# A change to a kernel

A Trainium2 kernel in raw Bass. Each change is traced through the code before it is run; then its result is given, and at the end why.

## The inputs

The reference program's inputs, by name, type and shape:

~~~text
L0_attn_x: float32 [2, 2048, 256]
L0_attn_qkv_w: float32 [256, 768]
L0_attn_qkv_b: float32 [768]
L0_attn_out_w: float32 [256, 256]
L0_attn_out_b: float32 [256]
L0_ffn_g1: float32 [256]
L0_ffn_be1: float32 [256]
L0_ffn_mix_w: float32 [256, 256]
L0_ffn_mix_b: float32 [256]
L0_ffn_g2: float32 [256]
L0_ffn_be2: float32 [256]
L0_ffn_router_w: float32 [256, 8]
L0_ffn_w1: float32 [8, 256, 1024]
L0_ffn_b1: float32 [8, 1024]
L0_ffn_w2: float32 [8, 1024, 256]
L0_ffn_b2: float32 [8, 256]
~~~

## The kernel

This version passes the check below. Parts that the changes do not touch are left out, as marked.

~~~python
import concourse.bass as bass
from concourse import mybir
from contextlib import ExitStack
F32 = mybir.dt.float32
BF16 = mybir.dt.bfloat16
I32 = mybir.dt.int32
U32 = mybir.dt.uint32
ALU = mybir.AluOpType
ACT = mybir.ActivationFunctionType
AX = mybir.AxisListType
B, S, D = 2, 2048, 256
H, HD = 16, 16
E, F = 8, 1024
P = 128
BH = B * H
T = B * S
NT = T // P
KT = S // P
QC = S // 512
KC = D // P
GT = 4
GROUPS = NT // GT
# ... lines 23 to 30 left out
UNITS = H // QUAD
REGION = T + P
ROW = D + 2
TILES = 71
EARLY = 36
EARLY_GROUPS = GROUPS - 2
SLOT_TILES = 6
class Mem:
    def __init__(self, nc, stack):
        self.nc, self.stack = nc, stack
    def sb(self, name, shape, dtype):
        return self.stack.enter_context(self.nc.sbuf_tensor(name, shape, dtype))
    def ps(self, name, shape, dtype=F32):
        return self.stack.enter_context(self.nc.psum_tensor(name, shape, dtype))
    def sem(self, name):
        return self.stack.enter_context(self.nc.semaphore(name))
class Chain:
    def __init__(self, engine, sem, base=0):
        self.engine, self.sem, self.base, self.n = engine, sem, base, 0
    def then(self, instruction):
        instruction.then_inc(self.sem, 1)
        self.n += 1
        self.engine.wait_ge(self.sem, self.base + self.n)
def constants(nc, dram, keep):
    with ExitStack() as stack:
# ... lines 56 to 61 left out
        loaded = m.sem("co_loaded")
        turned = m.sem("co_turned")
        with nc.Block() as block:
            @block.sync
            def _(sp):
                sp.wait_ge(zeroed, 1)
                sp.dma_start(b_in[0:lines, :], dram["b1"].rearrange("e (c p) -> (e c) p", p=P)
                             ).then_inc(loaded, 16)
            @block.tensor
            def _(pe):
                pe.wait_ge(filled, 4)
                pe.wait_ge(loaded, 16)
                nc.tensor.transpose(p_b[:, :], b_in[:, :], keep["identity"][:, :]).then_inc(turned, 1)
            @block.vector
            def _(dve):
                nc.vector.memset(b_in[:, :], 0.0).then_inc(zeroed, 1)
                dve.wait_ge(turned, 1)
                nc.vector.tensor_copy(keep["b1"][:, :, :].rearrange("p e c -> p (e c)"), p_b[:, 0:lines])
            @block.gpsimd
            def _(pool):
                for tile in (keep["identity"], keep["identity16"]):
                    nc.gpsimd.memset(tile[:, :], 0.0).then_inc(filled, 1)
                pool.wait_ge(filled, 2)
                for tile in (keep["identity"], keep["identity16"]):
                    nc.gpsimd.affine_select(out=tile[:, :], in_=tile[:, :], compare_op=ALU.not_equal, fill=1.0,
                                            base=0, pattern=[[-1, P]], channel_multiplier=1).then_inc(filled, 1)
def project(nc, dram, keep, hi_all, squares, key_sum, select):
    with ExitStack() as stack:
# ... lines 90 to 97 left out
        x_in = m.sb("x_in", [P, 2, GT, D], F32)
# ... lines 99 to 105 left out
        loaded_x = [m.sem(f"pj_loaded_x{i}") for i in range(2)]
# ... lines 107 to 120 left out
        stored = [m.sem(f"pj_stored{i}") for i in range(4)]
        x_rows = dram["x"].rearrange("b s c -> (b s) c")
        identity, v_all = keep["identity"], keep["v_all"]
        with nc.Block() as block:
            def store_parts(sp, b, c):
                for ft in range(4):
# ... lines 127 to 129 left out
                    sp.dma_start(dram["qk"][ft // 2][0, rows, cols], hi_all[:, ft, bass.ds(b * S + c * 512, 512)]
                                 ).then_inc(stored[ft], 16)
                    sp.dma_start(dram["qk"][ft // 2][1:, rows, cols].rearrange("t r n -> r t n"), lower[:, ft, :, :]
                                 ).then_inc(stored[ft], 16)
            @block.sync
            def _(sp):
                sp.dma_start(raw[:, 0:KC, :], dram["qkv_w"].rearrange("(s p) n -> p s n", p=P)).then_inc(loaded_w, 16)
                sp.dma_start(raw[:, KC, :], dram["qkv_b"].partition_broadcast(P)).then_inc(loaded_w, 16)
                sp.dma_start(trig[:, :, :, :].rearrange("p t h j -> p (t h j)"),
                             dram["trig"].partition_broadcast(P)).then_inc(loaded_w, 16)
                sp.sem_inc(x_turned, 4)
                for i in range(4):
                    sp.sem_inc(stored[i], 32)
                def load_x(u, g):
                    sp.dma_start(x_in[:, u, :, :], x_rows[bass.ds(g * 512, 512), :].rearrange("(a p) n -> p a n", p=P)
                                 ).then_inc(loaded_x[u], 16)
                load_x(0, 0)
                with sp.Fori(0, B) as b:
                    for c in range(QC):
                        sp.wait_ge(x_turned, b * (2 * QC) + 2 * c + 4)
                        load_x((c + 1) % 2, b * QC + c + 1 if c < QC - 1 else b * -QC + QC)
                        if c == 0:
                            continue
                        store_parts(sp, b, c - 1)
                    store_parts(sp, b, QC - 1)
                for i in range(4):
                    sp.wait_ge(stored[i], 32 * (GROUPS + 1))
            @block.vector
            def _(dve):
# ... lines 159 to 207 left out
            def _(act):
                act.sem_inc(xT_ready[0], 1)
                act.wait_ge(bias_ready, 1)
                def copy_xT(u, g):
                    act.wait_ge(x_turned, g * 2 + 1 + 4)
                    nc.scalar.activation(xT[:, u, 0, :], p_x[0][:, :], ACT.Identity).then_inc(xT_ready[0], 1)
                copy_xT(0, 0)
                with act.Fori(0, B) as b:
                    for c in range(QC):
                        for ft in range(5):
                            if ft < 4:
# ... lines 219 to 221 left out
                                total = key_sum[:, ft - 2, bass.ds(b * QC + c, 1)] if ft >= 2 else None
                                nc.scalar.activation(hi, p_qk[ft][:, :], ACT.Identity, bias=bias_qk[:, ft:ft + 1],
                                                     accum_out=total).then_inc(hi_ready, 1)
                            if ft > 0:
                                at = b * (4 * QC) + 4 * c + ft - 1
                                act.wait_ge(rest_ready, at + 1 + 4)
                                act.wait_ge(stored[ft - 1], b * (32 * QC) + 32 * c + 32)
# ... lines 229 to 232 left out
            def _(pool):
# ... lines 234 to 256 left out
            def _(pe):
# ... lines 258 to 261 left out
                def turn_x(u, pairs, g):
                    pe.wait_ge(loaded_x[u], pairs * 16 + 16)
# ... lines 264 to 293 left out
def load_head(engine, dram, bh, q_rows, k_rows, loaded):
    for n, (part_q, part_k) in enumerate(zip(Q_ORDER, K_ORDER)):
        rows = slice(n * HD, (n + 1) * HD)
        engine.dma_start(q_rows[rows, :], dram["qk"][0][part_q, bass.ds(bh * HD, HD), :]).then_inc(loaded, 16)
        engine.dma_start(k_rows[rows, :], dram["qk"][1][part_k, bass.ds(bh * HD, HD), :]).then_inc(loaded, 16)
def maxima(nc, dram, keep):
    with ExitStack() as stack:
# ... lines 301 to 310 left out
        loaded = m.sem("mx_loaded")
# ... lines 312 to 317 left out
        stored = m.sem("mx_stored")
        p_turn = p_s[0][:, 0:P // 2].bitcast(BF16)
        with nc.Block() as block:
            @block.sync
            def _(sp):
                wide = sp.value_load(keep["wide"][0:1, 0:1], min_val=0, max_val=P)
                with sp.If(wide > 0):
                    sp.sem_inc(stored, 16)
                    sp.sem_inc(parts_turned, 1)
                    with sp.Fori(0, BH) as bh:
                        sp.wait_ge(parts_turned, bh + 1)
                        load_head(sp, dram, bh, q_rows, k_rows, loaded)
                        sp.wait_ge(row_ready, bh + 1)
                        sp.dma_start(dram["negmax"][bass.ds(bh, 1), :, :].rearrange("o t (a n) -> (o t a) n", n=P),
                                     turned[:, :]).then_inc(stored, 16)
                    sp.wait_ge(stored, 16 * (BH + 1))
            @block.tensor
            def _(pe):
                wide = pe.value_load(keep["wide"][0:1, 0:1], min_val=0, max_val=P)
                with pe.If(wide > 0):
                    with pe.Fori(0, BH) as bh:
                        pe.wait_ge(loaded, (bh + 1) * (16 * 12))
                        for qt in range(KT):
                            if qt >= 2:
                                pe.wait_ge(reduced, bh * KT + qt - 1)
                            for c in range(QC):
                                last = nc.tensor.matmul(p_s[qt % 2][:, c * 512:(c + 1) * 512],
                                                        q_rows[0:ROWS, qt * P:(qt + 1) * P],
                                                        k_rows[0:ROWS, c * 512:(c + 1) * 512], start=True, stop=True)
                            last.then_inc(scored, 1)
                        pe.wait_ge(parts_ready, bh + 1)
                        nc.tensor.transpose(p_turn, columns[:, :],
                                            keep["identity16"][:, :]).then_inc(parts_turned, 1)
                        pe.wait_ge(row_ready, bh + 1)
            @block.vector
            def _(dve):
                wide = dve.value_load(keep["wide"][0:1, 0:1], min_val=0, max_val=P)
                with dve.If(wide > 0):
                    nc.vector.memset(columns[:, :], 0.0)
                    with dve.Fori(0, BH) as bh:
                        steps = Chain(dve, split, bh * 4)
                        for qt in range(KT):
                            dve.wait_ge(scored, bh * KT + qt + 1)
                            nc.vector.tensor_reduce(negmax[:, qt:qt + 1], p_s[qt % 2][:, :], AX.X, ALU.max, negate=True
                                                    ).then_inc(reduced, 1)
                        dve.wait_ge(reduced, bh * KT + KT)
                        dve.wait_ge(parts_turned, bh + 1)
                        steps.then(nc.vector.tensor_copy(parts[:, 0, :], negmax[:, :]))
                        steps.then(nc.vector.tensor_tensor(rest1[:, :], negmax[:, :], parts[:, 0, :], ALU.subtract))
                        steps.then(nc.vector.tensor_copy(parts[:, 1, :], rest1[:, :]))
                        steps.then(nc.vector.tensor_tensor(rest2[:, :], rest1[:, :], parts[:, 1, :], ALU.subtract))
                        nc.vector.tensor_copy(parts[:, 2, :], rest2[:, :]).then_inc(parts_ready, 1)
                        dve.wait_ge(parts_turned, bh + 2)
                        dve.wait_ge(stored, bh * 16 + 16)
                        nc.vector.tensor_copy(turned[:, :], p_turn[0:PARTS * KT, :]).then_inc(row_ready, 1)
def bounds(nc, dram, keep, hi_all, squares, key_sum, select):
    with ExitStack() as stack:
# ... lines 375 to 388 left out
        step = m.sem("bd_step")
# ... lines 390 to 398 left out
        stored = m.sem("bd_stored")
        with nc.Block() as block:
            @block.gpsimd
            def _(pool):
                nc.gpsimd.memset(zeros[:, :].bitcast(U32), 0).then_inc(zeroed, 1)
            @block.sync
            def _(sp):
                load_k(sp, dram, keep, 0, 0)
                sp.wait_ge(zeroed, 1)
                sp.dma_start(dram["negmax"][:, 1:, :].rearrange("h t n -> h (t n)"), zeros[:, :]).then_inc(stored, 16)
                sp.wait_ge(mid_ready, 1)
                for b in range(B):
                    sp.dma_start(dram["negmax"][b * H:(b + 1) * H, 0, :], negmid[32 * b:32 * b + H, :]
                                 ).then_inc(stored, 16)
                sp.wait_ge(stored, 16 * (1 + B))
            @block.tensor
            def _(pe):
                def per_head(dst, b, weights, moving, sem):
                    for c in range(QC):
                        tok = slice(b * S + c * 512, b * S + (c + 1) * 512)
                        for kc in range(KC):
                            last = nc.tensor.matmul(dst[32 * b:32 * b + 32, c * 512:(c + 1) * 512],
                                                    weights(kc, b), moving(kc, tok),
                                                    start=(kc == 0), stop=(kc == KC - 1))
                    last.then_inc(sem, 1)
                for b in range(B):
                    per_head(p_k, b, lambda kc, b: select[:, kc, :], lambda kc, t: squares[:, 2 + kc, t], k_normed)
                for b in range(B):
                    per_head(p_q, b, lambda kc, b: select[:, kc, :], lambda kc, t: squares[:, kc, t], q_normed)
                pe.wait_ge(longest_ready, 1)
                pe.wait_ge(mean_ready, 1)
                for b in range(B):
                    per_head(p_k, b, lambda kc, b: key_mean[:, kc, b, :], lambda kc, t: hi_all[:, kc, t], averaged)
                pe.wait_ge(narrow_ready, 1)
                nc.tensor.matmul(p_q[:, 0:1], ones[:, :], narrow[:, :], start=True, stop=True).then_inc(counted, 1)
            @block.scalar
            def _(act):
                act.wait_ge(longest_ready, 1)
                act.wait_ge(q_normed, B)
                nc.scalar.activation(bound[:, :], p_q[0:R, :], ACT.Sqrt, scale=longest[:, 0:1]
                                     ).then_inc(bound_ready, 1)
            @block.vector
            def _(dve):
# ... lines 442 to 453 left out
                dve.wait_ge(k_normed, B)
                v.tensor_reduce(longest[:, :], p_k[0:R, :], AX.X, ALU.max).then_inc(longest_ready, 1)
                dve.wait_ge(bound_ready, 1)
                dve.wait_ge(averaged, B)
# ... lines 458 to 465 left out
def inverse_root(dve, steps, out, var, w):
    v, half, y = dve, w["half"], out
# ... lines 468 to 470 left out
    for _ in range(2):
# ... lines 472 to 478 left out
ROOT_STEPS = 2 + 2 * 3 + 4
LN_SCALE_STEPS = 1 + 3 + ROOT_STEPS + 1
LN_STEPS = LN_SCALE_STEPS + 1
def norm_stats(dve, inp, w, tiles):
    for a in tiles:
        last = dve.bn_stats(w["stats"][:, a, :], inp[:, a, :])
    return last
# ... lines 486 to 488 left out
def norm_factors(dve, steps, w):
    stats = w["stats"]
    dve.tensor_tensor(w["mean2"], stats[:, :, 1], stats[:, :, 4], ALU.add)
    dve.scalar_tensor_tensor(w["var"], stats[:, :, 2], D * EPS, stats[:, :, 5], ALU.add, ALU.add)
    steps.then(dve.tensor_tensor(w["apart"], stats[:, :, 1], stats[:, :, 4], ALU.subtract))
    steps.then(dve.scalar_tensor_tensor(w["apart"], w["apart"], 0.25, w["apart"], ALU.mult, ALU.mult))
    steps.then(dve.scalar_tensor_tensor(w["var"], w["var"], 1.0 / D, w["apart"], ALU.mult, ALU.add))
    inverse_root(dve, steps, w["rstd"], w["var"], w)
    steps.then(dve.scalar_tensor_tensor(w["shift"], w["mean2"], -0.5, w["rstd"], ALU.mult, ALU.mult))
def layer_norm(dve, steps, out, inp, w):
    norm_scale(dve, steps, inp, w)
    for a in range(GT):
        last = dve.tensor_scalar(out[:, a, :], inp[:, a, :], w["rstd"][:, a:a + 1], w["shift"][:, a:a + 1],
                                 ALU.mult, ALU.add)
    steps.then(last)
def norm_scratch(m, name, tiles=GT):
    w = {"stats": m.sb(name + "_stats", [P, tiles, 6], F32),
         "bits": m.sb(name + "_bits", [P, tiles], I32)}
    for n in ("var", "apart", "mean2", "rstd", "shift", "half", "t"):
        w[n] = m.sb(f"{name}_{n}", [P, tiles], F32)
    return {n: t[tuple(slice(None) for _ in t.shape)] for n, t in w.items()}
# ... lines 510 to 514 left out
def attend_route_experts(nc, dram, keep):
# ... lines 516 to 522 left out
    FIRST = (2, 0, 1)
    JOBS = 10
    OUT_AT = {14: (0, 0), 16: (0, 2), 18: (1, 0), 20: (1, 2)}
    NORM_AT = {48: 0, 52: 1}
# ... lines 527 to 533 stand in the diff
        k_rows = keep["k_rows"]
        probs_at = BH * KT * HD
        q_at = probs_at + RING * PAIR * 512
        probs = keep["w2_place"][:, probs_at:q_at].rearrange("p (r n) -> p r n", r=RING)
# ... lines 538 to 549 left out
        rows = {n: m.sb("rt_" + n, [P, D], F32) for n in ("out_b", "g1", "be1", "mix_b", "g2", "be2")}
        x_in = m.sb("rt_x_in", [P, GT, D], F32)
        x1 = m.sb("rt_x1", [P, GT, D], F32)
        norm1 = m.sb("rt_norm1", [P, GT, D], F32)
        total = m.sb("rt_total", [P, GT, D], F32)
# ... lines 555 to 557 left out
        w = norm_scratch(m, "rt_ln")
# ... lines 559 to 586 left out
        W1_RING = 3
        XR = SLOT_TILES
        room = keep["place"]
        at_quad, at_v, at_probs = 2 * S, 2 * S * UNITS, 2 * S * UNITS + probs_at
# ... lines 591 to 618 left out
        loaded_x = m.sem("rt_loaded_x")
        constants_ready = m.sem("rt_constants_ready")
        carry_ready = m.sem("rt_carry_ready")
        step = m.sem("rt_step")
        x_biased = m.sem("rt_x_biased")
# ... lines 624 to 627 left out
        kept_stored = m.sem("rt_kept_stored")
# ... lines 629 to 633 left out
        placed = m.sem("rt_placed")
        scattered = m.sem("rt_scattered")
        sent = m.sem("rt_sent")
# ... lines 637 to 642 stand in the diff
        loaded_rows = [m.sem(f"ex_loaded_rows{r}") for r in range(XR)]
        loaded_b2 = m.sem("ex_loaded_b2")
        x_turned = m.sem("ex_x_turned")
# ... lines 646 to 651 left out
        added = m.sem("ex_added")
        x_rows = dram["x"].rearrange("b s c -> (b s) c")
        v_all = keep["v_all"]
        identity = keep["identity"]
        STEPS = 3 * LN_STEPS + 19
        LAST = GROUPS - 1
        EARLY_TURNS, TURNS = EARLY // XR, -(-TILES // XR)
        TAIL_TURNS = 3
        TAIL_AT = {2: (14, 16), 3: (18, 20), 9: (48,), 10: (52,), 11: (56, 58), 12: (60, 62),
                   17: (80,), 18: (84,), 19: (88, 90), 26: (114,)}
        ROUTER_AFTER, SEND_AFTER = 10, 15
        def slot(n):
            return n % RING if n < NB - 2 else n % RING + 2
        def held_before(n):
            earlier = [m for m in range(n) if slot(m) == slot(n)]
            return earlier[-1] if earlier else max(m for m in range(NB) if slot(m) == slot(n)) - NB
# ... lines 668 to 677 left out
        def spread(name):
            return rows[name][:, :].unsqueeze(1).broadcast_to([P, GT, D])
        def first_job(i):
            return (i - 1) * JOBS
        with nc.Block() as block:
            @block.sync
            def _(sp):
# ... lines 685 to 706 left out
                def load_x(i):
                    sp.wait_ge(x_biased, i + 1)
                    sp.dma_start(x_in[:, :, :], x_rows[bass.ds(i * 512, 512), :].rearrange("(a p) n -> p a n", p=P)
                                 ).then_inc(loaded_x, 16)
                def keep_sum(i):
                    sp.wait_ge(kept, i + 2)
                    sp.dma_start(dram["rows_out"][bass.ds(i * 512, 512), :].rearrange("(a p) n -> p a n", p=P),
                                 total[:, :, :]).then_inc(kept_stored, 16)
# ... lines 715 to 746 left out
                def load_rows(i, r):
                    row = sp.value_load(keep["tile_row"][0:1, bass.ds(i, 1)], min_val=0, max_val=E * REGION - P)
                    if not (isinstance(i, int) and i < XR):
                        sp.wait_ge(added, i * 16 - XR * 16 + 16)
                    sp.dma_start(rows_now[:, r, :], dram["rows_in"][bass.ds(row, P), :]).then_inc(loaded_rows[r], 16)
                def load_w1(i, u):
                    e = sp.value_load(keep["tile_expert"][0:1, bass.ds(i, 1)], min_val=0, max_val=E - 1)
                    src = dram["w1"][bass.ds(e, 1), :, :].rearrange("o (s p) n -> p (o s) n", p=P)
                    if not (isinstance(i, int) and i < W1_RING):
                        sp.wait_ge(hidden, i * 2 - W1_RING * 2 + 2)
                    sp.dma_start(w1_now[u][:, :, :], src).then_inc(loaded_w1[u], 16)
# ... lines 758 to 766 left out
                for q in range(UNITS):
                    load_q(1, QC - 1, q, LAST * UNITS + q)
                    repack(LAST * UNITS + q - 2)
                load_x(LAST)
                load_w2(0)
                load_w2(1)
                sp.wait_ge(scored, 2 * NG + LAST * NB + 2 * NG)
                load_w2(2)
                load_w2(3)
                keep_sum(LAST - 1)
                sp.wait_ge(planned, 1)
                sp.wait_ge(v_copied, GROUPS * UNITS)
                load_w1(0, 0)
                load_w1(1, 1)
                sp.wait_ge(scored, 2 * NG + LAST * NB + 3 * NG)
                load_w2(4)
                load_w2(5)
                repack(GROUPS * UNITS - 2)
                sp.wait_ge(sent, EARLY_GROUPS + 1)
                sp.wait_ge(weighed, LAST * NR + 3 * KT + LEAD)
                for r in range(XR):
                    load_rows(r, r)
                sp.wait_ge(scored, 2 * NG + LAST * NB + NB)
                load_w1(2, 2)
                sp.wait_ge(weighed, GROUPS * NR + LEAD)
                sp.dma_start(b2[:, :, :], dram["b2"].partition_broadcast(P)).then_inc(loaded_b2, 16)
                repack(GROUPS * UNITS - 1)
                for r in range(W1_RING, XR):
# ... lines 795 to 817 stand in the diff
                    pool.wait_ge(weighed, unit * KT + KT)
# ... lines 819 to 830 stand in the diff
                                                ).then_inc(total_ready, 1)
                        pool.wait_ge(total_ready, i * 2 + 1)
                        nc.gpsimd.tensor_tensor(total[:, :, :], total[:, :, :], spread("mix_b"), ALU.add
                                                ).then_inc(total_ready, 1)
                        pool.wait_ge(x2_ready, i + 1)
                        nc.gpsimd.tensor_tensor(total[:, :, :], x1[:, :, :], x2[:, :, :], ALU.add
                                                ).then_inc(kept, 1)
                        pool.wait_ge(norm2_ready, i + 1)
                        nc.gpsimd.tensor_tensor(sent_rows[:, 1, :, 0:D], norm1[:, :, :], spread("be2"), ALU.add
# ... lines 840 to 862 left out
                g.iota(pad_home[:, :, :], pattern=[[P, E], [0, 2]], base=2 * T, channel_multiplier=1
# ... lines 864 to 869 left out
                copy_v(0, (0, 0))
                for q in range(1, UNITS):
                    copy_v(q, (0, q))
                copy_v(UNITS, (1 // QC, 0))
                pool.wait_ge(loaded_w, 16 * 9)
                pool.sem_inc(kept, 1)
# ... lines 876 to 891 stand in the diff
                    pool.wait_ge(x_turned, i + 1)
                    nc.gpsimd.tensor_tensor(biased[:, :], b2[:, bass.ds(e, 1), :].rearrange("p o n -> p (o n)"),
                                            rows_now[:, r, D + 1:D + 2].broadcast_to([P, D]), ALU.mult
# ... lines 895 to 899 left out
                    if not (isinstance(i, int) and i == 0):
                        pool.wait_ge(added, i * 16)
                    nc.gpsimd.tensor_tensor(spare_y[:, :], zero_rows[:, 0:1], zero_rows[:, 1:2], ALU.add)
                    nc.gpsimd.indirect_dma_start(
                        out=dram["rows_out"], in_=y[:, u, :], in_offset=None,
                        out_offset=bass.IndirectOffsetOnAxis(ap=rows_now[:, r, D:D + 1].bitcast(U32), axis=0),
                        compute_op=ALU.add
                    ).then_inc(added, 16)
                def send_last(k):
                    if k == 0:
                        pool.wait_ge(placed, LAST + 1)
# ... lines 911 to 918 left out
                for turn in range(TAIL_TURNS + 1):
                    for r in range(XR):
                        i = turn * XR + r
# ... lines 922 to 924 left out
                        if i == SEND_AFTER + GT:
                            pool.wait_ge(scattered, GROUPS * (16 * 2 * GT))
                            pool.sem_inc(sent, 1)
                with pool.Fori(TAIL_TURNS + 1, EARLY_TURNS) as turn:
                    for r in range(XR):
                        finish(turn * XR + r, r)
                pool.wait_ge(planned, 2)
                pool.wait_ge(kept_stored, 16 * (GROUPS + 1))
                with pool.Fori(EARLY_TURNS, TURNS - 1) as turn:
                    for r in range(XR):
                        finish(turn * XR + r, r)
                for i in range((TURNS - 1) * XR, TILES):
                    finish(i, i % XR)
                pool.wait_ge(added, TILES * 16)
            @block.scalar
            def _(act):
                def exponentials(i, routed):
                    for n in range(NB):
                        act.wait_ge(scored, i * NB + scored_before(n) + 2 * NG)
# ... lines 944 to 950 stand in the diff
                    nc.scalar.activation(prob[:, :, :], logit[:, :, :], ACT.Exp).then_inc(router_exp, 1)
                def silu(i, r):
                    u = r % 2
                    e = act.value_load(keep["tile_expert"][0:1, bass.ds(i, 1)], min_val=0, max_val=E - 1)
                    act.wait_ge(y_done, i + 1)
                    for fc in range(FC):
                        if fc % (FC // 2) == 0:
                            act.wait_ge(hidden, i * 2 + 1 + fc // (FC // 2))
                        last = nc.scalar.activation(hT[:, u, fc, :], p_h[u][:, fc, :], ACT.Silu,
                                                    bias=keep["b1"][:, bass.ds(e, 1), fc])
                        if fc % (FC // 2) == FC // 2 - 1:
                            last.then_inc(h_ready, 1)
                def copy_xT(i, r):
                    act.wait_ge(x_turned, i + 1)
                    nc.scalar.activation(xT[:, r % 2, :, :], p_x[:, :, :], ACT.Identity).then_inc(xT_ready, 1)
                def scale_y(i, r):
                    u = r % 2
                    act.wait_ge(y_done, i + 3)
                    if not (isinstance(i, int) and i < 2):
                        act.wait_ge(added, i * 16 - 16)
                    nc.scalar.activation(y[:, u, :], p_y[u][:, :], ACT.Identity, scale=rows_now[:, r, D + 1:D + 2]
                                         ).then_inc(y_scaled, 1)
                def tile(turn, r, left):
                    i = turn * XR + r
                    if left > 1:
                        silu(i + 1, (r + 1) % XR)
                    if left > 3:
                        copy_xT(i + 3, (r + 3) % XR)
                    scale_y(i, r)
                exponentials(0, False)
                for i in range(1, GROUPS):
# ... lines 982 to 989 left out
                for turn in range(TAIL_TURNS):
                    for r in range(XR):
                        tile(turn, r, TILES)
                        if turn * XR + r == ROUTER_AFTER:
                            router(LAST)
                with act.Fori(TAIL_TURNS, EARLY_TURNS - 1) as turn:
                    for r in range(XR):
                        tile(turn, r, TILES)
                act.wait_ge(planned, 2)
                with act.Fori(EARLY_TURNS - 1, TURNS - 1) as turn:
                    for r in range(XR):
# ... lines 1001 to 1006 stand in the diff
                    q, g = n // NG, n % NG
                    if g == 0 or n == 2:
                        pe.wait_ge(loaded_k[q], (i // QC) * (16 * 6) + 16 * (6 if q == 0 else 7))
# ... lines 1010 to 1027 left out
                def turn(src, kc, job):
# ... lines 1029 to 1056 left out
                def route(i, at, job):
                    if at in OUT_AT:
                        half, first = OUT_AT[at]
# ... lines 1060 to 1066 left out
                    elif at in MIX_AT:
                        half, first = MIX_AT[at]
                        return product(mix_w, turned, (2 * half, 2 * half + 1), D, job, (first, first + 1))
                    elif at in SENT_AT:
                        pe.wait_ge(norm2_ready, i + 1)
                        turn(sent_rows[:, 0, :, 0:D], SENT_AT[at], job)
# ... lines 1073 to 1075 left out
                    elif at == COUNT_AT:
# ... lines 1077 to 1080 left out
                def attend(i, routed, is_last, job):
                    for n in range(NB):
# ... lines 1083 to 1090 left out
                        if routed:
                            job = job + route(i - 1, n, job)
                    return job
                pe.sem_inc(o_copied, 1)
                pe.sem_inc(small_read, 1)
                for n in FIRST:
                    score(0, n)
# ... lines 1098 to 1104 stand in the diff
                    if not (isinstance(i, int) and i == 0):
                        pe.wait_ge(xT_ready, i)
                    for kc in range(KC):
                        last = nc.tensor.transpose(p_x[:, kc, :], rows_now[:, r, kc * P:(kc + 1) * P], identity[:, :])
                    last.then_inc(x_turned, 1)
                def hide(turn, r, i):
                    u, slot = r % 2, r % W1_RING
                    pe.wait_ge(xT_ready, i + 1)
                    pe.wait_ge(loaded_w1[slot], turn * (16 * (XR // W1_RING)) + 16 * (r // W1_RING) + 16)
# ... lines 1114 to 1131 left out
                def tile(turn, r, left, between=None):
                    i = turn * XR + r
# ... lines 1134 to 1149 left out
                pe.wait_ge(o_copied, GROUPS * UNITS + 1)
# ... lines 1151 to 1169 left out
            def _(dve):
# ... lines 1171 to 1177 left out
                def copy_out(i, q):
# ... lines 1179 to 1190 left out
                    v.tensor_tensor(o_sb[q % 2][:, :], o_sb[q % 2][:, :], den[:, :], ALU.mult).then_inc(o_normed, 1)
                def route(i, steps, job, beside):
# ... lines 1193 to 1195 left out
                    def add_total(out, half):
                        job.arrived()
                        tiles = slice(2 * half, 2 * half + 2)
                        v.tensor_tensor(out[:, tiles, :], small[:, :].rearrange("p (a n) -> p a n", a=2),
                                        total[:, tiles, :], ALU.add).then_inc(small_read, 1)
                    dve.wait_ge(x_biased, i + 2)
# ... lines 1202 to 1212 left out
                    if not beside:
                        dve.wait_ge(norm1_ready, i + 1)
                        v.tensor_tensor(total[:, :, :], x1[:, :, :], norm1[:, :, :], ALU.add).then_inc(total_ready, 1)
# ... lines 1216 to 1227 left out
                    else:
                        v.tensor_tensor(total[:, :, :], x1[:, :, :], x2[:, :, :], ALU.add).then_inc(kept, 1)
# ... lines 1230 to 1279 left out
                    for n in range(2):
                        last = v.tensor_tensor(picked[:, n, :, :], chosen[:, n, :, :], place[:, :, :], ALU.mult)
# ... lines 1282 to 1288 left out
                v.tensor_scalar(carry[:, :], iota_e[:, :], float(REGION), None, ALU.mult).then_inc(carry_ready, 1)
# ... lines 1290 to 1294 left out
                for i in range(1, LAST):
                    job = Job(first_job(i))
                    steps = Chain(dve, step, (i - 1) * STEPS)
                    copy_out(i - 1, UNITS - 1)
                    route(i - 1, steps, job, True)
                    assert job.n == JOBS and steps.n == STEPS, (job.n, steps.n)
                job = Job(first_job(LAST))
                steps = Chain(dve, step, (LAST - 1) * STEPS)
                copy_out(LAST - 1, UNITS - 1)
                making = Chain(dve, made)
                plan_early(nc, dve, making, carry, keep, scratch, planned)
                route(LAST - 1, steps, job, True)
                job = Job(first_job(GROUPS))
                steps = Chain(dve, step, LAST * STEPS)
# ... lines 1309 to 1314 stand in the diff
    steps.then(v.scalar_tensor_tensor(count[:, :], iota_e[:, :], -float(REGION), carry[:, :], ALU.mult, ALU.add))
    steps.then(v.tensor_scalar(tiles_i[:, :], count[:, :], float(up), None, ALU.add))
    steps.then(v.tensor_scalar(tiles_i[:, :], tiles_i[:, :], 7, None, ALU.logical_shift_right))
    steps.then(v.tensor_copy(tiles[:, :], tiles_i[:, :]))
def running_sum(v, steps, scratch):
    tiles, cum, cum2 = scratch["tiles"], scratch["cum"], scratch["cum2"]
    steps.then(v.tensor_copy(cum[:, :], tiles[:, :]))
# ... lines 1322 to 1332 left out
def add_jumps(v, steps, jump, scratch):
    passed, row, iota_t = scratch["passed"], scratch["row"], scratch["iota_t"]
    steps.then(v.tensor_tensor(passed[:, :, :], passed[:, :, :],
                               jump[:, :].unsqueeze(1).broadcast_to([P, EARLY, E]), ALU.mult))
    steps.then(v.tensor_reduce(row[:, :], passed[:, :, :], AX.X, ALU.add))
    steps.then(v.scalar_tensor_tensor(row[:, :], iota_t[:, :], float(P), row[:, :], ALU.mult, ALU.add))
def plan_early(nc, dve, steps, carry, keep, scratch, planned):
    v = nc.vector
    count, tiles, used, row = (scratch[n] for n in ("count", "tiles", "used", "row"))
# ... lines 1342 to 1344 left out
    steps.then(v.tensor_tensor(used[:, :], tiles[:, :], cum[:, :], ALU.subtract))
    steps.then(v.tensor_scalar(used[:, :], used[:, :], float(EARLY), 0.0, ALU.add, ALU.max))
    steps.then(v.tensor_tensor(used[:, :], used[:, :], tiles[:, :], ALU.min))
    steps.then(v.tensor_scalar(count[:, :], tiles[:, :], -float(P), float(REGION), ALU.mult, ALU.add))
    add_jumps(v, steps, count, scratch)
    v.tensor_copy(keep["tile_row"][:, 0:EARLY], row[:, :]).then_inc(planned, 1)
def plan_rest(nc, dve, steps, carry, keep, scratch, ended, planned):
    v = nc.vector
    count, tiles, used, row = (scratch[n] for n in ("count", "tiles", "used", "row"))
    rest = TILES - EARLY
    v.tensor_copy(keep["ends"][:, :], carry[:, :]).then_inc(ended, 1)
    count_tiles(v, steps, carry, scratch, P - 1)
    steps.then(v.tensor_tensor(tiles[:, :], tiles[:, :], used[:, :], ALU.subtract))
    cum = running_sum(v, steps, scratch)
    find_experts(v, steps, cum, scratch, keep["tile_expert"][:, EARLY:TILES])
    steps.then(v.tensor_tensor(count[:, 0:E - 1], used[:, 1:E], used[:, 0:E - 1], ALU.subtract))
    steps.then(v.tensor_tensor(count[:, 0:E - 1], count[:, 0:E - 1], tiles[:, 0:E - 1], ALU.subtract))
    steps.then(v.tensor_scalar(count[:, E - 1:E], tiles[:, E - 1:E], -1.0, None, ALU.mult))
    steps.then(v.tensor_scalar(count[:, :], count[:, :], float(P), float(REGION), ALU.mult, ALU.add))
    add_jumps(v, steps, count, scratch)
    steps.then(v.scalar_tensor_tensor(row[:, :], used[:, 0:1].broadcast_to([P, EARLY]), float(P), row[:, :],
# ... lines 1366 to 1434 stand in the diff
        keep = {
            "identity": m.sb("identity", [P, P], F32),
            "identity16": m.sb("identity16", [P, P], BF16),
            "ends": m.sb("ends", [P, E], I32),
            "tile_expert": m.sb("tile_expert", [P, TILES], I32),
            "tile_row": m.sb("tile_row", [P, TILES], I32),
# ... lines 1441 to 1451 left out
        with ExitStack() as first:
            f = Mem(nc, first)
            hi_all = keep["w2_place"][:, BH * KT * HD:].bitcast(BF16).rearrange("p (k n) -> p k n", k=4)
            squares = keep["w1_place"][:, 2 * T:4 * T].bitcast(BF16).rearrange("p (k n) -> p k n", k=4)
            key_sum = f.sb("key_sum", [P, KC, GROUPS], F32)
            select = f.sb("select", [P, KC, 32], BF16)
            project(nc, dram, keep, hi_all, squares, key_sum, select)
# ... lines 1459 to 1465 stand in the diff
          'w1': 'L0_ffn_w1', 'b1': 'L0_ffn_b1', 'w2': 'L0_ffn_w2', 'b2': 'L0_ffn_b2'}
def _trig_table():
    import numpy as np
    inv_freq = (1.0 / 10000.0 ** (np.arange(0, HD, 2, dtype=np.float32) / np.float32(HD))).astype(np.float32)
    angle = np.arange(H, dtype=np.float32)[:, None] * inv_freq[None, :]
    return np.stack([np.cos(angle), np.sin(angle)]).astype(np.float32).reshape(-1)
def kernel(**inputs):
# ... lines 1473 to 1477 left out
    arrays, dram = {}, {}
# ... lines 1479 to 1481 left out
    for name, a in arrays.items():
        dram[name[3:]] = nc.dram_tensor(name, a.shape, _mybir.dt.from_np(a.dtype), kind="ExternalInput").ap()
    dram["out"] = nc.dram_tensor("out_0", (B, S, D), F32, kind="ExternalOutput").ap()
    dram["qk"] = [nc.dram_tensor(f"{n}_parts", (PARTS, BH * HD, S), BF16, kind="Internal").ap() for n in "qk"]
    dram["negmax"] = nc.dram_tensor("negmax", (BH, PARTS, S), BF16, kind="Internal").ap()
    dram["rows_in"] = nc.dram_tensor("rows_in", (E * REGION, ROW), F32, kind="Internal").ap()
    dram["rows_out"] = nc.dram_tensor("rows_out", (2 * T + E * P, D), F32, kind="Internal").ap()
    dram["kept"] = nc.dram_tensor("kept", (T, D), F32, kind="Internal").ap()
# ... lines 1490 to 1492 left out
~~~

## The check

Each version is built for the chip and then run in the instruction-level simulator with its race detector on. The run must end, and the outputs must be finite and agree with the reference within bounds. A version can fail by a data race, a semaphore race, a deadlock, NaN or inf, wrong values, a read of memory that it has not written, or a refusal by the build. The simulator fills memory that was never written with NaN and refuses most reads of bytes that still belong to an earlier tile. The race detector takes semaphore waits and drains, with what follows from them, as order. Queue order serves between TensorE's matmuls and transposes, except in the row-tile case below; on another engine it does not order a compute instruction's write after an earlier compute instruction's read, whatever the distance. It also counts as data races, when nothing orders them, two engines on one PSUM bank and 32-partition quadrant, reads included; two matmuls from different row tiles of one tiling mode into one bank and quadrant; and two Pool instructions in which different Q7 cores both read or both write the same 16 partitions, the cores being counted from each operand's start partition. A wait on an engine's compute instruction covers its earlier compute instructions. Most reads of SBUF or PSUM bytes last written under another tensor's name are refused, padding included.

## Change 1, to the kernel above

~~~diff
--- before.py
+++ after.py
@@ -527,7 +527,7 @@
     MIX_AT = {56: (0, 0), 58: (0, 2), 60: (1, 0), 62: (1, 2)}
     SENT_AT = {80: 0, 84: 1}
     ROUTER_AT = {88: 0, 90: 4}
-    COUNT_AT = 114
+    COUNT_AT = 118
     assert NB % RING == 2 and NB % BUFFERS == 2
     with ExitStack() as stack:
         m = Mem(nc, stack)
@@ -637,6 +637,19 @@
         padded = m.sem("rt_padded")
         made = m.sem("rt_made")
         ended = m.sem("rt_ended")
+        PIECES = NT // GT
+        BY_ACT = 3
+        final = room[:, at_quad:at_quad + NT * D].rearrange("p (a n) -> p a n", a=NT)
+        w_final = norm_scratch(m, "cb_ln", NT)
+        loaded_sum = [m.sem(f"cb_loaded{g}") for g in range(PIECES)]
+        step_final = m.sem("cb_step")
+        normed_act = m.sem("cb_normed_act")
+        normed_dve = m.sem("cb_normed_dve")
+        stored = m.sem("cb_stored")
+        sums = dram["rows_out"][0:T, :].rearrange("(p a) n -> p a n", p=P)
+        out_rows = dram["out"].rearrange("b s c -> (b s) c").rearrange("(p a) n -> p a n", p=P)
+        def piece(g):
+            return slice(g * GT, (g + 1) * GT)
         planned = m.sem("ex_planned")
         loaded_w2 = m.sem("ex_loaded_w2")
         loaded_w1 = [m.sem(f"ex_loaded_w1_{u}") for u in range(W1_RING)]
@@ -795,23 +808,41 @@
                     load_w1(r, r % W1_RING)
                 def load_turn(turn, tiles):
                     for r in range(tiles):
+                        load_rows(turn * XR + r, r)
                         load_w1(turn * XR + r, r % W1_RING)
-                        load_rows(turn * XR + r, r)
-                with sp.Fori(1, EARLY_TURNS) as turn:
+                with sp.Fori(1, TAIL_TURNS + 1) as turn:
                     load_turn(turn, XR)
                 keep_sum(LAST)
-                sp.wait_ge(ended, 1)
-                for e in range(E):
+                def pad(e):
                     end = sp.value_load(keep["ends"][0:1, e:e + 1], min_val=0, max_val=E * REGION - P)
                     sp.dma_start(dram["rows_in"][bass.ds(end, P), 0:D], zero_rows[:, :]).then_inc(padded, 16)
                     sp.dma_start(dram["rows_in"][bass.ds(end, P), D:ROW], pad_home[:, e, :].bitcast(F32)
                                  ).then_inc(padded, 16)
+                sp.wait_ge(ended, 1)
+                for turn in range(TAIL_TURNS + 1, EARLY_TURNS):
+                    for r in range(XR):
+                        load_rows(turn * XR + r, r)
+                        load_w1(turn * XR + r, r % W1_RING)
+                        if (turn - TAIL_TURNS - 1) * XR + r < E:
+                            pad((turn - TAIL_TURNS - 1) * XR + r)
                 sp.wait_ge(padded, 32 * E)
                 sp.wait_ge(sent, GROUPS + 1)
                 sp.wait_ge(planned, 2)
                 with sp.Fori(EARLY_TURNS, TURNS - 1) as turn:
                     load_turn(turn, XR)
                 load_turn(TURNS - 1, TILES - (TURNS - 1) * XR)
+                sp.wait_ge(added, TILES * 16)
+                for g in range(PIECES):
+                    sp.dma_start(final[:, piece(g), :], sums[:, piece(g), :]).then_inc(loaded_sum[g], 16)
+                def store(g):
+                    sp.dma_start(out_rows[:, piece(g), :], final[:, piece(g), :]).then_inc(stored, 16)
+                for k in range(PIECES - BY_ACT):
+                    sp.wait_ge(normed_dve, k + 1)
+                    store(BY_ACT + k)
+                    if k % 2 == 0 and k // 2 < BY_ACT:
+                        sp.wait_ge(normed_act, k // 2 + 1)
+                        store(k // 2)
+                sp.wait_ge(stored, 16 * PIECES)
             @block.gpsimd
             def _(pool):
                 def copy_v(unit, heads):
@@ -819,12 +850,12 @@
                     nc.gpsimd.tensor_copy(v_one[heads[1] % 2][:, :, :, 0:HD],
                                           v_all[:, bass.ds(heads[0] * H + heads[1] * QUAD, QUAD), :, :]
                                           ).then_inc(v_copied, 1)
+                def add_bias(i):
+                    pool.wait_ge(loaded_x, i * 16 + 16)
+                    pool.wait_ge(kept_stored, i * 16 + 16)
+                    nc.gpsimd.tensor_tensor(total[:, :, :], x_in[:, :, :], spread("out_b"), ALU.add
+                                            ).then_inc(x_biased, 1)
                 def route(i, q):
-                    if q == 0:
-                        pool.wait_ge(loaded_x, i * 16 + 16)
-                        pool.wait_ge(kept_stored, i * 16 + 16)
-                        nc.gpsimd.tensor_tensor(total[:, :, :], x_in[:, :, :], spread("out_b"), ALU.add
-                                                ).then_inc(x_biased, 1)
                     if q == 1:
                         pool.wait_ge(norm1_ready, i + 1)
                         nc.gpsimd.tensor_tensor(total[:, :, :], x1[:, :, :], norm1[:, :, :], ALU.add
@@ -876,16 +907,14 @@
                 pool.sem_inc(sent, 1)
                 pool.sem_inc(x_biased, 1)
                 pool.sem_inc(kept_stored, 16)
-                for i in range(1, GROUPS - 1):
+                add_bias(0)
+                for i in range(1, GROUPS):
                     for q in range(UNITS):
-                        copy_v(i * UNITS + q + 1, ((i + (q + 1) // UNITS) // QC, (q + 1) % UNITS))
+                        if i < LAST or q + 1 < UNITS:
+                            copy_v(i * UNITS + q + 1, ((i + (q + 1) // UNITS) // QC, (q + 1) % UNITS))
+                        if q == UNITS - 1:
+                            add_bias(i)
                         route(i - 1, q)
-                for q in range(UNITS):
-                    if q + 1 < UNITS:
-                        copy_v(LAST * UNITS + q + 1, (B - 1, q + 1))
-                    else:
-                        route(LAST, 0)
-                    route(LAST - 1, q)
                 def finish(i, r):
                     u = r % 2
                     e = pool.value_load(keep["tile_expert"][0:1, bass.ds(i, 1)], min_val=0, max_val=E - 1)
@@ -944,7 +973,7 @@
                         act.wait_ge(weighed, i * NR + rounds_reading(held_before(n)) + LEAD)
                         nc.scalar.activation(probs[:, slot(n), :], p_s[n % BUFFERS][:, :], ACT.Exp
                                              ).then_inc(exp_done, 1)
-                        if routed and n == 96:
+                        if routed and n == 104:
                             router(i - 1)
                 def router(i):
                     act.wait_ge(shifted, i + 1)
@@ -1001,6 +1030,12 @@
                         tile(turn, r, TILES)
                 for i in range((TURNS - 1) * XR, TILES):
                     tile(TURNS - 1, i % XR, TILES - i)
+                act.wait_ge(step_final, LN_SCALE_STEPS)
+                for a in range(BY_ACT * GT):
+                    last = nc.scalar.activation(final[:, a, :], final[:, a, :], ACT.Identity,
+                                                bias=w_final["shift"][:, a:a + 1], scale=w_final["rstd"][:, a:a + 1])
+                    if a % GT == GT - 1:
+                        last.then_inc(normed_act, 1)
             @block.tensor
             def _(pe):
                 def score(i, n):
@@ -1098,7 +1133,7 @@
                 attend(0, False, False, 0)
                 pe.wait_ge(loaded_w, 16 * 9)
                 pe.wait_ge(constants_ready, 8)
-                with pe.Fori(1, GROUPS - 1) as i:
+                for i in range(1, GROUPS - 1):
                     attend(i, True, False, first_job(i))
                 def turn_x(turn, r, i):
                     pe.wait_ge(loaded_rows[r], turn * 16 + 16)
@@ -1309,6 +1344,18 @@
                 copy_out(LAST, UNITS - 1)
                 route(LAST, steps, job, False)
                 plan_rest(nc, dve, making, carry, keep, scratch, ended, planned)
+                final_steps = Chain(dve, step_final)
+                for g in range(PIECES):
+                    dve.wait_ge(loaded_sum[g], 16)
+                    last = norm_stats(v, final, w_final, range(g * GT, (g + 1) * GT))
+                final_steps.then(last)
+                norm_factors(v, final_steps, w_final)
+                assert final_steps.n == LN_SCALE_STEPS, final_steps.n
+                for a in range(BY_ACT * GT, NT):
+                    last = v.tensor_scalar(final[:, a, :], final[:, a, :], w_final["rstd"][:, a:a + 1],
+                                           w_final["shift"][:, a:a + 1], ALU.mult, ALU.add)
+                    if a % GT == GT - 1:
+                        last.then_inc(normed_dve, 1)
 def count_tiles(v, steps, carry, scratch, up):
     iota_e = scratch["iota_e"]
     count, tiles_i, tiles = scratch["count"], scratch["tiles_i"], scratch["tiles"]
@@ -1366,69 +1413,6 @@
                                       ALU.mult, ALU.add))
     v.tensor_scalar(keep["tile_row"][:, EARLY:TILES], row[:, 0:rest], carry[:, E - 1:E], None, ALU.min
                     ).then_inc(planned, 1)
-def combine(nc, dram):
-    HALF = NT // 2
-    PIECES = NT // GT
-    BY_ACT = (range(0, HALF), range(0, HALF // 2))
-    BY_DVE = (range(0), range(HALF // 2, HALF))
-    with ExitStack() as stack:
-        m = Mem(nc, stack)
-        total = m.sb("cb_total", [P, NT, D], F32)
-        w = [norm_scratch(m, f"cb_ln{half}", HALF) for half in range(2)]
-        loaded = [m.sem(f"cb_loaded{g}") for g in range(PIECES)]
-        step = m.sem("cb_step")
-        normed_act = m.sem("cb_normed_act")
-        normed_dve = m.sem("cb_normed_dve")
-        stored = m.sem("cb_stored")
-        sums = dram["rows_out"][0:T, :].rearrange("(p a) n -> p a n", p=P)
-        out_rows = dram["out"].rearrange("b s c -> (b s) c").rearrange("(p a) n -> p a n", p=P)
-        STEPS = LN_SCALE_STEPS
-        def piece(g):
-            return slice(g * GT, (g + 1) * GT)
-        with nc.Block() as block:
-            @block.sync
-            def _(sp):
-                for g in range(PIECES):
-                    sp.dma_start(total[:, piece(g), :], sums[:, piece(g), :]).then_inc(loaded[g], 16)
-                def store(g):
-                    sp.dma_start(out_rows[:, piece(g), :], total[:, piece(g), :]).then_inc(stored, 16)
-                for g in range(HALF // GT):
-                    sp.wait_ge(normed_act, g + 1)
-                    store(g)
-                for g in range(HALF // GT // 2):
-                    sp.wait_ge(normed_dve, g + 1)
-                    store(HALF // GT + HALF // GT // 2 + g)
-                    sp.wait_ge(normed_act, HALF // GT + g + 1)
-                    store(HALF // GT + g)
-                sp.wait_ge(stored, 16 * PIECES)
-            @block.vector
-            def _(dve):
-                v = nc.vector
-                steps = Chain(dve, step)
-                for half in range(2):
-                    tiles = total[:, half * HALF:(half + 1) * HALF, :]
-                    for g in range(HALF // GT):
-                        dve.wait_ge(loaded[half * HALF // GT + g], 16)
-                        last = norm_stats(v, tiles, w[half], range(g * GT, (g + 1) * GT))
-                    steps.then(last)
-                    norm_factors(v, steps, w[half])
-                    assert steps.n == STEPS * (half + 1), steps.n
-                    for a in BY_DVE[half]:
-                        last = v.tensor_scalar(tiles[:, a, :], tiles[:, a, :], w[half]["rstd"][:, a:a + 1],
-                                               w[half]["shift"][:, a:a + 1], ALU.mult, ALU.add)
-                        if a % GT == GT - 1:
-                            last.then_inc(normed_dve, 1)
-            @block.scalar
-            def _(act):
-                for half in range(2):
-                    tiles = total[:, half * HALF:(half + 1) * HALF, :]
-                    act.wait_ge(step, STEPS * (half + 1))
-                    for a in BY_ACT[half]:
-                        last = nc.scalar.activation(tiles[:, a, :], tiles[:, a, :], ACT.Identity,
-                                                    bias=w[half]["shift"][:, a:a + 1],
-                                                    scale=w[half]["rstd"][:, a:a + 1])
-                        if a % GT == GT - 1:
-                            last.then_inc(normed_act, 1)
 def program(nc, dram):
     with ExitStack() as stack:
         m = Mem(nc, stack)
@@ -1459,7 +1443,6 @@
             bounds(nc, dram, keep, hi_all, squares, key_sum, select)
         maxima(nc, dram, keep)
         attend_route_experts(nc, dram, keep)
-        combine(nc, dram)
 _NAMES = {'x': 'L0_attn_x', 'qkv_w': 'L0_attn_qkv_w', 'qkv_b': 'L0_attn_qkv_b', 'out_w': 'L0_attn_out_w',
           'out_b': 'L0_attn_out_b', 'g1': 'L0_ffn_g1', 'be1': 'L0_ffn_be1', 'mix_w': 'L0_ffn_mix_w',
           'mix_b': 'L0_ffn_mix_b', 'g2': 'L0_ffn_g2', 'be2': 'L0_ffn_be2', 'router_w': 'L0_ffn_router_w',
~~~

### Trace

1. The hunks, in order.
 - `COUNT_AT` goes from 114 to 118.
 - New names inside `attend_route_experts`: `final` over `room[:, at_quad:...]`, `w_final`, `loaded_sum`, `step_final`, `normed_act`, `normed_dve`, `stored`, `sums`, `out_rows`.
 - SP: `load_turn` issues rows before w1. Turns 4 and 5 are unrolled with the pads between them, and the final loads and stores are appended.
 - Pool: the bias add leaves `route(i, 0)` and becomes `add_bias(i)`, placed one unit earlier.
 - ACT: the router point goes from n == 96 to 104, and the final normalisation is appended.
 - PE: the middle group loop becomes a Python `range`.
 - DVE: the final statistics and normalisation are appended.
 - `combine` and its call are removed.

2. `COUNT_AT`. On PE, `route(i, at, job)` dispatches by position: `at in OUT_AT`, ..., `at in MIX_AT`, `at in SENT_AT`, `elif at == COUNT_AT`. For groups 0 to 6 the caller is `attend`, with `for n in range(NB)` and `route(i - 1, n, job)`. The SP waits step from 3*NG to NB, and 8 groups of 512 queries over 16 heads and 16 key tiles fit NB = 128. Position 118 is then visited, so the count product of those groups moves four blocks later.

3. Is the last group visited in the same way? Its route work belongs to no `attend`. It is spread over the expert tail by a separate table: `TAIL_AT = {2: (14, 16), 3: (18, 20), 9: (48,), ..., 17: (80,), 18: (84,), 19: (88, 90), 26: (114,)}`. Compared with the maps, 14 to 20 are the `OUT_AT` keys, 48 and 52 `NORM_AT`, 56 to 62 `MIX_AT`, 80 and 84 `SENT_AT`, 88 and 90 `ROUTER_AT`, and 114 was the old `COUNT_AT`. No hunk touches this table. After the change it still names 114, and 118 appears in no entry.

4. What does PE do with 114 now? `114 == 118` is false and 114 is in none of the maps, so no count product is issued for group LAST = 7. A position without work is harmless to `route`, since `attend` passes every n from 0 to NB-1. The line that walks `TAIL_AT` is left out, so whether an assertion on the tail's job total exists cannot be seen.

5. Who waits for that product? `JOBS = 10`. One job each for the halves of OUT and MIX (2 + 2), NORM 2, SENT 2, ROUTER 1 and COUNT 1 gives 10, so the count is a job. On DVE, `job = Job(first_job(GROUPS))` starts at 70, and `route(LAST, steps, job, False)` runs the same body as groups 0 to 5, for which `assert job.n == JOBS` demands 10 arrivals. PE supplies nine for the last group. The tenth `job.arrived()` has no producer, as PE issues no later route job. The body of `arrived` is left out, but it is the consumer side of PE's job sequence.

6. Follow it on. `plan_rest` comes after `route(LAST, ...)` on DVE and holds the increment of `ended` and the second increment of `planned`. SP stops at `sp.wait_ge(ended, 1)` before loading tile 24. ACT and Pool stop at `planned >= 2` at the latest, and PE runs out of rows. No engine can move again.

7. Does the new pad order make a cycle even without this? SP now waits for `ended` before `load_rows(24, 0)`. If the keys of `TAIL_AT` were tile numbers, position 26 would need tile 26, which is loaded after `ended`. But ACT runs `router(LAST)` after tile 10, while the router product has key 19. Tile numbers would already block the old code there, so the keys count about two places per tile and 26 is near tile 13. SP's loads of tiles 0 to 23, those from tile 6 on through `sp.Fori(1, TAIL_TURNS + 1)`, stand ahead of its wait for `ended`. That cycle does not exist. Pads: turns 4 and 5 give 12 places, indices 0 to 7 pad once each, and `padded` reaches 32*E.

8. `add_bias`. `kept_stored` starts at 16, and `add_bias(i)` needs 16*(i+1), hence `keep_sum(i-1)`. That needs `kept >= i+1`, which `route(i-1, 1)` supplies at q = 1 of the same iteration, ahead of q = 3. For i = 7 this is the old order. For i = 1: `kept` 2, store, `kept_stored` 32, `add_bias(1)` passes. `load_x(i)` needs `x_biased >= i+1`, given by `add_bias(i-1)`. SP's placement for the middle groups is left out. The printed last group issues `load_x(LAST)` and then `keep_sum(LAST - 1)`, which fits.

9. `final`. It is NT*D = 8192 fp32 from element 4096 of `place`, written by DMA after `added >= TILES*16`. The Trainium skill's DMA page says the full increment means that the data has landed. Each y depends on that tile's matmuls and loads, so expert buffers in that area are finished with. The loads write under `place`'s own name before DVE's `loaded_sum[g] >= 16` read. `rows_out` is read after all accumulates.

10. Final normalisation. ACT waits for `step_final` at `LN_SCALE_STEPS`, which DVE reaches after reading all eight pieces and writing `shift`. DVE's own scaling follows the same chain waits. DVE makes `normed_dve` 5 and ACT makes `normed_act` 3. SP's k = 0..4 stores pieces 3..7, and k = 0, 2, 4 stores 0, 1, 2, making eight stores and `stored` = 128. The operands are SBUF fp32 with [P,1] scalars, legal on both engines. New scratch is below 2 KiB per partition, while the removed `combine` no longer allocates 32 KiB.

11. PE `range(1, GROUPS - 1)`: the same indices 1 to 6 with constant semaphore thresholds. The ACT move to 104 is still after the router products at 88 and 90 and before the count at 118, so the moved pair agrees within `attend`.

12. Weighing. Steps 7 to 11 close as far as printed. Steps 3 to 6 do not: the tail table keeps 114 while the test compares with 118, so the last group's count product vanishes on every schedule. DVE then waits for a tenth job and `ended` never comes. An unseen build assertion could catch it earlier, but the printed lines lead to a hang.

Verdict before the run: it deadlocks (chance of passing: 5 in 100).

### Result

The version deadlocked.

~~~text
DeadlockException: Deadlock detected!
simulate(): machine quiescent with 15 timeline(s) still parked — deadlock:
  The program has branches, so an instruction said to be still to come may never run.
  Core 0: DVE is stuck at I-29819 (TensorTensor, kernel.py:1312): at_small_done (Sem163) is 79 and must be >= 80. Everything found on this core that
~~~

## Trying a fix

Steps 3 to 6 found it: the message's `at_small_done` at 79, with 80 required, is 8 groups of `JOBS = 10` minus step 5's missing tenth job. `COUNT_AT = 118` set it off. The repair has to make `TAIL_AT` name the count position again.

~~~diff
--- before.py
+++ after.py
@@ -672,5 +672,5 @@
         TAIL_TURNS = 3
         TAIL_AT = {2: (14, 16), 3: (18, 20), 9: (48,), 10: (52,), 11: (56, 58), 12: (60, 62),
-                   17: (80,), 18: (84,), 19: (88, 90), 26: (114,)}
+                   17: (80,), 18: (84,), 19: (88, 90), 26: (COUNT_AT,)}
         ROUTER_AFTER, SEND_AFTER = 10, 15
         def slot(n):
~~~

Key 26 now passes 118 to `route`, so the last group's count product is issued at its old place in the tail, job 80 arrives, and `plan_rest` can raise `ended` and `planned`. No count or space changes. The risk is what the deadlock hid: the pads among the loads of turns 4 and 5, and the final loads, normalisation and stores over `place`, which have not run to the end yet. Steps 7 to 10 find them ordered. Chance of passing: 85 in 100.

The patched version passed the check.

The run confirms that the pass needed only the tail entry, and that the pads, loads and stores behind it end with right values in the simulator; the patched version was not run on a chip. It cures the fault and gives up nothing. That key 26's entry reaches `route` rested on a left-out line. The forecast's "No count or space changes" holds for thresholds and buffers; the number of jobs that PE issues rises by one, from 79 to 80. Its "has to" holds only if `COUNT_AT` keeps 118: taking that constant back to 114 would also make the two agree (not run), but would undo that part of the change. `TAIL_AT` still spells its other positions as literals.

## Why change 1 failed

A wait for at least a count passes only if the increments that the program supplies add up to that count; the rule comes from the code and the message. Before the change `COUNT_AT` and the last entry of `TAIL_AT` both said 114, two spellings with nothing printed to tie them. A chip would hang as well (not run), since the program holds no instruction to supply the missing increment; the Trainium skill's page on hangs lists unsatisfiable semaphore waits as a cause.

The trace in hindsight. The forecast before the first run was right, and steps 3 to 5 decided it. One detail of step 6 is doubtful: it stops SP at `ended`. Pool's `send_last(0)` waits for `placed` at `LAST + 1`, and DVE probably raises that only after the stuck instruction. Pool would then likely stop near tile 15 (the line that calls `send_last` is left out), and SP earlier than `ended`, in `load_rows`, on `added` for about tile 22 or 23. The hang is the same either way. The first result settles the doubt in steps 4 and 12 about a build assertion: the build let the program through. Step 5 rested on the left-out body of `arrived`, and the message bears it out. Step 7's reading that tail keys count about two places per tile rested on a left-out line; the patched version keeps key 26 and the new pad order and passes, so no cycle arises there. Steps 2 and 8 rest on the values of `NB` and `UNITS`, and the lines that set `NB` and `QUAD` are not printed.

To carry over. When a position constant that a dispatcher compares against is moved, look for every schedule that spells the same position as a literal, here the tail table, and recount the jobs of each group that such a schedule serves.
